# A change to a kernel

A Trainium2 kernel in Tile. Each change is traced through the code before it is run; then its result is given, and at the end why.

## The inputs

From the reference program:

~~~python
kernel_name = 'mk_adj_ffn_d2_adj_256_5bc4c6'
~~~

The reference program's inputs, by name, type and shape:

~~~text
x: float32 [128, 64, 256]
adj: float32 [128, 64, 64]
L0_gnn_epsilon: float32 []
L0_gnn_W1: float32 [256, 1024]
L0_gnn_b1: float32 [1024]
L0_gnn_rms_weight: float32 [1024]
L0_gnn_W2: float32 [1024, 256]
L0_gnn_b2: float32 [256]
L0_ffn_gate_w: float32 [64, 256]
L0_ffn_lattice_weights: float32 [64, 256, 256]
L0_ffn_out_w: float32 [256, 256]
L0_ffn_out_b: float32 [256]
L0_ffn_ln_g: float32 [256]
L0_ffn_ln_b: float32 [256]
L1_gnn_W_rel: float32 [256, 256]
L1_gnn_b_rel: float32 [256]
L1_gnn_W_root: float32 [256, 256]
L1_gnn_ln_gamma: float32 [256]
L1_gnn_ln_beta: float32 [256]
L1_ffn_Wg: float32 [256, 8]
L1_ffn_bg: float32 [8]
L1_ffn_bias: float32 [8]
L1_ffn_W1: float32 [8, 256, 512]
L1_ffn_b1: float32 [8, 512]
L1_ffn_W2: float32 [8, 512, 256]
L1_ffn_b2: float32 [8, 256]
~~~

## The kernel

This version passes the check below. Parts that the changes do not touch are left out, as marked.

~~~python
from contextlib import ExitStack
import concourse.bass as bass
import concourse.tile as tile
from concourse import mybir
from concourse.bass import ds, ts
from concourse.masks import make_identity, make_upper_triangular
from concourse._compat import with_exitstack
F32 = mybir.dt.float32
BF16 = mybir.dt.bfloat16
I32 = mybir.dt.int32
U32 = mybir.dt.uint32
ENG = mybir.EngineType
# ... lines 13 to 16 left out
PSUM = bass.MemoryType.PSUM
P = 128
def rows_of(vec, n=P):
    return bass.AP(tensor=vec.tensor, offset=vec.offset, ap=[[0, n], [1, vec.shape[0]]])
class Ops:
    def __init__(self, nc, small, ident, eps):
        self.nc, self.small, self.ident, self.eps = nc, small, ident, eps
    def std(self, out, var, eps, scale=1.0):
        self.nc.scalar.activation(out, var, AF.Sqrt, bias=self.eps[eps], scale=scale)
# ... lines 26 to 49 left out
    def rstd(self, var, eps, out=None):
        if out is None:
            out = self.small.tile([P, var.shape[1]], F32, name="rstd")
        self.nc.scalar.activation(out, var, AF.Ln, bias=self.eps[eps], scale=1.0)
        self.nc.scalar.activation(out, out, AF.Exp, scale=-0.5)
# ... lines 55 to 62 left out
    def transpose(self, pt, x):
        n = x.shape[1]
        for k in range(2):
            for t in range(n):
                self.nc.tensor.transpose(pt[:, k, ts(t, P)], x[:, t, ts(k, P)], self.ident)
def chain(blocks, make, key=None):
    key = key or make.__name__
    def advance(b, n=1):
# ... lines 71 to 73 left out
        for _ in range(n):
            if next(B[key], B) is B:
                break
    return advance
class Router:
    def __init__(self, tc, pool, small, dram, n, D, E, K, T, pg, S, epoch, name, R, likely, halves, total=None, like=None):
        nc = tc.nc
        self.tc, self.nc, self.pool, self.small = tc, nc, pool, small
        self.n, self.D, self.E, self.K, self.T, self.pg, self.S, self.name = n, D, E, K, T, pg, S, name
# ... lines 83 to 91 left out
        self.W = D + 2
        assert T == 2 and epoch == 4 and n % self.EP == 0 and S % pg == 0 and (5 * T * P <= S or S >= n)
        assert self.pages <= 4 * P and self.spare + pg < 2 ** 24
        if like is None:
# ... lines 96 to 101 left out
        self.R = R
# ... lines 103 to 105 left out
        self.total, self.each = total, (1 if total is not None else K)
# ... lines 107 to 114 left out
        if self.J > 1:
            self.nth = self.iota([P, self.J, E], [[1, self.J], [0, E]], 0, "nth")
            self.end, self.delta, self.alloc, self.none = (
                pool.tile([P, E], F32, name=name + x) for x in ("endrow", "delta", "alloc", "none"))
            self.used = pool.tile([P, 1], F32, name=name + "used")
            for t, v in ((self.delta, 0), (self.alloc, 1), (self.used, E), (self.none, 1)):
                nc.gpsimd.memset(t, float(v))
            nc.vector.tensor_scalar(self.end, self.base, float(S), None, op0=ALU.add)
        self.filler = pool.tile([P, pg // P, self.W], F32, name=name + "filler")
        nc.gpsimd.memset(self.filler, 0.0)
        fill_to = self.filler[:, :, D].bitcast(I32)
        if total is None:
            self.answer = dram.tile([n * K, D], F32, name=name + "y")
            nc.gpsimd.iota(fill_to, pattern=[[0, pg // P]], base=n * K, channel_multiplier=0)
        else:
            nc.gpsimd.iota(fill_to, pattern=[[P, pg // P]], base=n, channel_multiplier=1)
            for i in range(2):
                nc.sync.dma_start(out=total[n + i * pg:n + (i + 1) * pg, :].rearrange("(t p) d -> p t d", p=P),
                                  in_=self.filler[:, :, :D])
        self.table = dram.tile([self.spare + (pg if total is None else 2 * pg), self.W], F32, name=name + "x")
        self.taken = None
        self.fill(nc.sync, self.spare)
    def look(self, m):
# ... lines 138 to 144 stand in the diff
        v.tensor_scalar(t, self.map[:, 0, :m], float(self.spare), None, op0=ALU.subtract)
        v.tensor_mul(t, t, self.taken[:, :m])
        v.memset(self.firsts, 0.0)
        v.tensor_scalar(self.firsts[:, :m], t, float(self.spare), None, op0=ALU.add)
        self.full_pages -= m
        if self.total is not None:
            nc, pg, more = self.nc, self.pg, self.pool.tile([P, self.pg // P], I32, name=self.name + "more")
            nc.gpsimd.iota(more, pattern=[[P, pg // P]], base=self.n + pg, channel_multiplier=1)
            self.fill(nc.sync, self.spare + pg)
            with nc.allow_non_contiguous_dma(reason="a column"):
                nc.sync.dma_start(out=self.table[self.spare + pg:self.spare + 2 * pg, self.D:self.D + 1].bitcast(I32)
                                  .rearrange("(t p) d -> p (t d)", p=P), in_=more)
            self.full_pages = -(-(self.K * self.n - self.E * (2 * self.pg - 1) - m * self.pg) // (2 * self.pg)) * 2
    def look_back(self):
        self.seen = self.pool.tile([P, self.E], F32, name=self.name + "seen")
        self.nc.vector.tensor_sub(self.seen, self.run[:, 0, :], self.base)
    def iota(self, shape, pattern, m, name):
        t = self.pool.tile(shape, F32, name=self.name + name)
        i = self.small.tile([P, 320], I32, name="iota", bufs=1)[:, :t.free_size()]
        if len(shape) == 3:
            i = i.rearrange("p (a b) -> p a b", b=shape[2])
        self.nc.gpsimd.iota(i, pattern=pattern, base=0, channel_multiplier=m)
        self.nc.vector.tensor_copy(t, i)
# ... lines 168 to 170 left out
        self.run = counts.tile([P, self.T, self.E], F32, name=self.name + "run")
# ... lines 172 to 174 left out
    def alone(self, ins, group, *others):
        for g in (group, *others):
            self.tc.declare_no_dep(ins, group=self.name + g, reason="disjoint rows")
        self.tc.add_to_no_dep_group(self.name + group, ins)
    def fill(self, engine, row):
# ... lines 180 to 182 left out
        self.alone(i.ins, "fill", "send", "late", "full")
    def choosing(self, logits, B):
        nc, T, E, K, n = self.nc, self.T, self.E, self.K, self.name
# ... lines 186 to 201 left out
        if K > 2:
            marks = self.work.tile([P, T, E], BF16, name=n + "marks")
            B["marks"] = [marks]
            with nc.allow_low_precision("a token's experts differ: each sum is 0 or 1"):
# ... lines 206 to 212 left out
        v, E, S, n = self.nc.vector, self.E, float(self.S), self.name
        t, new, cum = (self.work.tile([P, E], F32, name=n + x, bufs=1) for x in ("t", "new", "cum"))
        run = lambda: self.run[:, 0, :]
# ... lines 216 to 277 left out
        nc, T, K, D, n = self.nc, self.T, self.K, self.D, self.name
# ... lines 279 to 286 left out
        D, d = self.D, b * self.T * P * self.each
# ... lines 288 to 298 left out
    def placing(self, B):
        nc, T, E, K, n = self.nc, self.T, self.E, self.K, self.name
        hot = B["hot"]
        pos, cnt = self.psum[:, 0], self.psum[:, 1]
        run = self.run
        self.run = self.counts.tile([P, T, E], F32, name=n + "run")
# ... lines 305 to 308 left out
        place = self.work.tile([P, T, E], F32, name=n + "place", bufs=1)
        nc.vector.tensor_add(place, pos, run)
        yield
        if self.J > 1:
            over = self.work.tile([P, T, E], F32, name=n + "over", bufs=1)
            nc.vector.tensor_tensor(over, place, self.end.unsqueeze(1).to_broadcast([P, T, E]), op=ALU.is_ge)
# ... lines 315 to 317 left out
            nc.vector.tensor_add(place, place, over)
            yield
        prod = self.work.tile([P, T, K, E], F32, name=n + "prod", bufs=1)
        nc.vector.tensor_mul(prod, hot.rearrange("p t e k -> p t k e"), place.unsqueeze(2).to_broadcast([P, T, K, E]))
# ... lines 322 to 328 left out
    def send(self, row, xs, late, ranks=None, tiles=None):
        groups = ("late", "send") if late else ("send", "late")
# ... lines 331 to 336 left out
    def reply(self, i, x, y):
        d = self.nc.gpsimd.indirect_dma_start(
            out=self.answer[:, :],
            out_offset=bass.IndirectOffsetOnAxis(ap=x[:, self.D:self.D + 1].bitcast(I32), axis=0),
            in_=y, in_offset=None, bounds_check=self.n * self.K - 1, oob_is_err=False)
        self.alone(d.ins, "reply")
        if i >= self.R * self.E:
            self.tc.add_to_no_dep_group(self.name + "last", d.ins)
# ... lines 345 to 351 left out
    def page_table(self, scratch):
# ... lines 353 to 355 left out
        def small(shape, _):
# ... lines 357 to 361 left out
        run, cnt = self.run[:, 0, :], small([E], "cnt")
# ... lines 363 to 379 left out
        if self.taken is not None:
            v.tensor_sub(full, full, self.taken)
        v.tensor_scalar(first, full, float(self.R), None, op0=ALU.min)
# ... lines 383 to 386 left out
        if self.halves:
            ends, upto = small([E], "ends"), small([E], "upto")
            count = small([1], "count")
            v.scalar_tensor_tensor(ends, left, 0.0, part, op0=ALU.is_gt, op1=ALU.subtract)
            v.tensor_tensor_scan(upto, ends, self.zero[:, :E], 0.0, op0=ALU.add, op1=ALU.add)
            v.scalar_tensor_tensor(count, upto[:, E - 1:E], float(self.likely_pages - self.likely_halves),
                                   cum[:, V - 1:V], op0=ALU.add, op1=ALU.max)
        if self.seen is None:
            v.tensor_copy(self.total_pages, count)
        else:
            far = small([1], "far")
            v.scalar_tensor_tensor(cnt, first, -float(pg), self.seen, op0=ALU.mult, op1=ALU.add)
            if self.taken is not None:
# ... lines 400 to 404 left out
        kind, two, three, exp, nth, row, no = (
            small([4], x) for x in ("pkind", "ptwo", "pthree", "pexp", "pnth", "prow", "pno"))
# ... lines 407 to 419 left out
        v.scalar_tensor_tensor(nth, two, float(self.R), nth, op0=ALU.mult, op1=ALU.add)
# ... lines 421 to 424 left out
        if self.taken is not None:
# ... lines 426 to 436 left out
        v.tensor_scalar(no, kind, float(V), None, op0=ALU.is_lt)
# ... lines 438 to 452 left out
    def page_lists(self, scratch):
# ... lines 454 to 461 left out
        run, cnt, full, left, big, half, two, one, row = self.run[:, 0, :], *(small(E) for _ in range(8))
# ... lines 463 to 476 left out
        exp, nth, no = (small(4) for _ in range(3))
        most = small(1)
        for m, (num, step) in enumerate(((two, 2 * pg), (one, pg), (half, 0))):
# ... lines 480 to 482 left out
            elif m == 1:
# ... lines 484 to 511 left out
    def fill_end(self, e, engine, issuer):
        if e % 4 == 0:
            _, self.ends = self.nc.values_load_multi_w_load_instructions(
                self.last[0:1, e:e + 4], engines=[engine], min_val=0, max_val=self.spare - self.pg,
                skip_runtime_bounds_check_because="the rows of an expert end in its chunk")
        self.fill(issuer, self.ends[e % 4])
    def load(self, what, i, engine):
        top = (self.spare, self.E - 1)[what % 2]
        _, v = self.nc.values_load_multi_w_load_instructions(
# ... lines 521 to 523 left out
    def needed(self, n):
        _, (v,) = self.nc.values_load_multi_w_load_instructions(
# ... lines 526 to 528 left out
    def load_first(self, e, engine):
        _, v = self.nc.values_load_multi_w_load_instructions(
            self.firsts[0:1, e:e + 4], engines=[engine], min_val=0, max_val=self.spare,
            skip_runtime_bounds_check_because="a first page, or that of zeros")
        return v
    def fetch_first(self, row, out):
        d = self.nc.sync.dma_start(out=out, in_=self.table[ds(row, self.pg), :].rearrange("(t p) d -> p t d", p=P))
        self.tc.declare_no_dep(d.ins, group=self.name + "late", reason="full pages get no rows")
    def fetch_rows(self, row, out, n):
        self.nc.sync.dma_start(out=out, in_=self.table[ds(row, n), :].rearrange("(t p) d -> p t d", p=min(n, P)))
    def fetch(self, i, row, out, n=None):
        d = self.nc.sync.dma_start(out=out, in_=self.table[ds(row, n or self.pg), :].rearrange("(t p) d -> p t d", p=P))
        if i < self.full_pages:
            self.tc.declare_no_dep(d.ins, group=self.name + "fill", reason="full pages have no filler rows")
            self.tc.add_to_no_dep_group(self.name + "full", d.ins)
def staggered(n, stages, first=0):
    for s in range(first + min(lag for lag, _ in stages), n + max(lag for lag, _ in stages)):
        for lag, f in stages:
            if first <= s - lag < n:
                f(s - lag)
@with_exitstack
def two_layer_gnn_moe_kernel(ctx: ExitStack, tc: tile.TileContext, a: dict, out: bass.AP):
    nc = tc.nc
    x_in, adjT = a["x"], a["adjT"]
    N, D = x_in.shape
    G = adjT.shape[1]
    assert D == 2 * P and 2 * G == P
    KD = D // P
    T = 2
    C = T * P
    NB = N // C
    E0 = a["L0_ffn_lattice_weights"].shape[0]
    H0 = a["L0_gnn_W1"].shape[1]
# ... lines 562 to 568 stand in the diff
    FOLD = 2
    LOOK = 20
    KF = F1 // P
    ctx.enter_context(tc.manual_schedule(engines={ENG.PE, ENG.DVE, ENG.Activation}))
    const = ctx.enter_context(tc.tile_pool(name="const", bufs=1))
    small = ctx.enter_context(tc.tile_pool(name="small", bufs=3))
    counts = ctx.enter_context(tc.tile_pool(name="counts", bufs=3))
    dram = ctx.enter_context(tc.tile_pool(name="dram", bufs=1, space=bass.MemoryType.DRAM))
    ident = const.tile([P, P], F32, name="ident")
    make_identity(nc, ident)
    eps = {}
    for i, v in enumerate((1e-5, 1e-6, 1e-10)):
        eps[v] = const.tile([P, 1], F32, name=f"eps{i}")
        nc.gpsimd.memset(eps[v], v)
    ops = Ops(nc, small, ident, eps)
    def load_rows(pool, name, engine=nc.scalar):
        t = pool.tile([P, a[name].shape[0]], F32, name="r_" + name)
        engine.dma_start(out=t, in_=rows_of(a[name]))
        return t
    def load_columns(pool, name, engine=nc.scalar):
        t = pool.tile([P, a[name].shape[0] // P], F32, name="c_" + name)
        with nc.allow_non_contiguous_dma(reason="small vector"):
            engine.dma_start(out=t, in_=a[name].rearrange("(c p) -> p c", p=P))
        return t
    def load_matrix(pool, name, engine=nc.scalar):
        t = pool.tile([P, a[name].shape[0] // P, a[name].shape[1]], F32, name="m_" + name)
        engine.dma_start(out=t, in_=a[name].rearrange("(k p) f -> p k f", p=P))
        return t
    def row_parts(rest, name):
        part = small.tile([P, D], BF16, name="part", bufs=1)
        out = const.tile([P, D], BF16, name="p_" + name)
# ... lines 600 to 610 left out
    def clear_adjacency(pool, engine):
        for i in range(4):
            at = pool.tile([P, T, P], F32, name=f"at{i}")
            engine.memset(at, 0.0)
            adjacency.append(at)
    def load_adjacency(b):
        at = adjacency[b % 4 - 4]
        for g in range(2):
            nc.sync.dma_start(out=at[g * G:(g + 1) * G, :, g * G:(g + 1) * G],
                              in_=adjT[2 * b * T + g:2 * (b + 1) * T:2].rearrange("t m n -> m t n"))
        return at
    x1_dram = [dram.tile([C, D], F32, name=f"x1_{b}") for b in range(NB)]
    rs1 = const.tile([P, NB, T], F32, name="rs1")
    W = D + 2
    lat_pool = tc.tile_pool(name="lat", bufs=1)
    lat = lat_pool.__enter__().tile([P, E0, KD, D], F32, name="lat")
    lat_w = a["L0_ffn_lattice_weights"].rearrange("e (k p) d -> p e k d", p=P)
    EB = 4
    free = [E0]
    def borrowed():
        free[0] -= EB
        return lat[:, free[0]:free[0] + EB].rearrange("p e k d -> p (e k d)").rearrange("p (c n) -> p c n", n=C)
    w1_view = borrowed()
    w2_view = borrowed()
    hTs = [borrowed(), borrowed()]
    sq = borrowed()
    pair = borrowed()
# ... lines 638 to 643 stand in the diff
        clear_adjacency(c0, nc.gpsimd)
        mean = c0.tile([P, P], F32, name="mean")
        nc.gpsimd.memset(mean, 1.0 / H0)
        route = pmix.tile([P, 2, T, E0], F32, name="route")
        rms_p = pmix.tile([P, C + T * E0], F32, name="rms_p")
        rms_b, pg = rms_p[:, :C], rms_p[:, C:].rearrange("p (t e) -> p t e", e=E0)
        blocks = [dict() for _ in range(NB)]
        def load0(b):
            B = blocks[b]
            B["x"] = x = x_view[:, b % 4 * T:(b % 4 + 1) * T, :]
            nc.sync.dma_start(out=x, in_=by_tile(x_in[ts(b, C), :]))
            B["at"] = load_adjacency(b)
        load0(0)
        epsilon = c0.tile([P, 1], F32, name="epsilon")
        nc.scalar.dma_start(out=epsilon, in_=rows_of(a["L0_gnn_epsilon"]))
        eye = c0.tile([P, P], F32, name="eye")
        nc.scalar.preload_act_table_set("natural_log_exp_and_others")
        w1 = w1_view.rearrange("p c n -> p (c n)").rearrange("p (k f) -> p k f", k=KD)
        nc.sync.dma_start(out=w1, in_=a["L0_gnn_W1"].rearrange("(k p) f -> p k f", p=P))
        b1 = load_columns(c0, "L0_gnn_b1")
        load0(1)
        w2 = w2_view
        late = {}
        def load_late(b):
            if b == 0:
                late["L0_gnn_b2"] = load_rows(c0, "L0_gnn_b2", nc.sync)
                late["rms_w"] = load_columns(c0, "L0_gnn_rms_weight", nc.sync)
                nc.sync.dma_start(out=w2, in_=a["L0_gnn_W2"].rearrange("(k p) f -> p k f", p=P))
                late["gate_wT"] = load_matrix(c0, "L0_ffn_gate_wT", nc.sync)
                for name in ("L0_ffn_out_b", "L1_gnn_b_rel"):
                    late[name] = load_rows(c0, name, nc.sync)
        def split_late(b):
            if b < 3:
                name = ("L0_gnn_b2", "L0_ffn_out_b", "L1_gnn_b_rel")[b]
                late[name] = row_parts(late[name], name)
        def norm_a(b):
            B = blocks[b]
            B["mv"] = ops.stats(B["x"])
        def norm_n(b):
            yield from ops.gathering(blocks[b]["x"], blocks[b], "mv")
# ... lines 684 to 686 left out
        def norm_s(b):
            blocks[b]["rs"] = ops.rstd(blocks[b]["mv"][:, :, 1], 1e-5)
# ... lines 689 to 696 left out
        def aggregate(b):
            B = blocks[b]
            pa = psum.tile([P, KD, C], F32, name="ps")
            for k in range(KD):
                for t in range(T):
                    nc.tensor.matmul(pa[:, k, ts(t, P)], lhsT=B["xn"][:, t, ts(k, P)], rhs=B["at"][:, t, :],
                                     start=True, stop=True)
            B["aggT"] = aggT = pair[:, 4 + b % 2 * KD:4 + (b % 2 + 1) * KD, :]
            nc.scalar.copy(aggT, pa)
        def hidden(b, j):
            B = blocks[b]
            B["ph", j] = ph = ph_pool.tile([P, 2, C], F32, name="ph")
            for c in range(2):
                for k in range(KD):
                    nc.tensor.matmul(ph[:, c, :], lhsT=w1[:, k, ts(2 * j + c, P)], rhs=B["aggT"][:, k, :],
                                     start=(k == 0), stop=(k == KD - 1))
            for c in range(2):
                nc.scalar.activation(sq[:, 2 * j + c, :], ph[:, c, :], AF.Square,
                                     bias=b1[:, 2 * j + c:2 * j + c + 1], scale=1.0)
# ... lines 716 to 721 left out
        def rms(b):
            nc.tensor.matmul(rms_b, lhsT=mean, rhs=sq[:, 0, :], start=True, stop=True)
            blocks[b]["rms"] = ops.rstd(rms_b, 1e-6, work.tile([P, C], F32, name="rms", bufs=1))
            nc.scalar.preload_act_table_set("silu_and_others")
        def scale(b):
            B = blocks[b]
            B["hT"] = hT = hTs[b % 2]
            for c in range(KH):
                nc.vector.scalar_tensor_tensor(hT[:, c, :], B["ph", c // 2][:, c % 2, :], b1[:, c:c + 1], B["rms"],
                                               op0=ALU.add, op1=ALU.mult)
                nc.scalar.activation(hT[:, c, :], hT[:, c, :], AF.Silu, scale=late["rms_w"][:, c:c + 1])
# ... lines 733 to 735 left out
        def project(b, t, lo, hi):
            B = blocks[b]
            if t == 0 and lo == 0:
                B["po"] = psum.tile([P, T, D], F32, name="ps")
                nc.tensor.matmul(B["po"], lhsT=r0.ones, rhs=late["L0_gnn_b2"], start=True, stop=False)
            for c in range(lo, hi):
                nc.tensor.matmul(B["po"][:, t, :], lhsT=B["hT"][:, c, ts(t, P)], rhs=w2[:, c, :],
                                 start=False, stop=(t == T - 1 and c == KH - 1))
        def residual_a(b):
# ... lines 745 to 748 left out
            yield from ops.gathering(x1, B, "mv1")
        def residual_s(b):
            ops.rstd(blocks[b]["mv1"][:, :, 1], 1e-5, rs1[:, b, :])
        def residual_b(b):
# ... lines 753 to 756 left out
            B["xs"] = xs = work.tile([P, T, K0, W], F32, name="xs", bufs=3)
            for t in range(T):
                nc.scalar.activation(xs[:, t, :, :D], x1[:, t, :].unsqueeze(1).to_broadcast([P, K0, D]),
                                     AF.Identity, bias=nm[:, t:t + 1], scale=rs[:, t:t + 1])
            nc.sync.dma_start(out=by_tile(x1_dram[b]), in_=x1)
        def turn(b):
            B = blocks[b]
            pt = psum.tile([P, KD, C], F32, name="ps")
            ops.transpose(pt, B["xs"][:, :, 0, :])
            B["xn1T"] = xn1T = work.tile([P, KD, C], F32, name="xn1T", bufs=1)
            nc.scalar.copy(xn1T, pt)
        def gate(b):
            B = blocks[b]
            for t in range(T):
                for k in range(KD):
                    nc.tensor.matmul(pg[:, t, :], lhsT=B["xn1T"][:, k, ts(t, P)], rhs=late["gate_wT"][:, k, :],
                                     start=(k == 0), stop=(k == KD - 1))
        def choose(b):
            yield from r0.choosing(pg, blocks[b])
        def weigh(b):
            B = blocks[b]
            B["w"] = r0.weigh(b, B["top"], B["xs"])
        def count(b):
            r0.count(blocks[b]["marks"])
        def normalize(b):
            yield from r0.normalize(*blocks[b]["w"])
        def slots(b):
            yield from r0.placing(blocks[b])
        def place(b):
            send(b, 0)
            if b == READY - 1:
                r0.look_back()
            if b == LOOK:
                r0.look(EARLY)
        def send(b, k):
            B = blocks[b]
            r0.release(k, *B["w"], B["xs"])
            r0.send(B["row"], B["xs"], b > LOOK, (k,))
        def load_lattice(b):
            n = free[0] // 16
# ... lines 797 to 802 stand in the diff
        norm_e(0)
        for _ in norm_b(0):
# ... lines 805 to 811 stand in the diff
        r0.begin(counts, work, route)
        H, R, Q, V, S, Y = (chain(blocks, f) for f in (choose, residual_a, square_sum, normalize, slots, scale))
        M, X = (rest(chain(blocks, f)) for f in (norm_n, norm_b))
        L, U = (chain(blocks, lambda b, half=half: r0.keep_books(b, half), ("books", half)) for half in range(2))
        staggered(NB, (
            (0, lambda b: hidden(b, 0)),
            (0, lambda b: hidden(b, 1)),
            (2, R),
            (-2, lambda b: load0(b) if b > 1 else None),
            (3, H),
            (2, R),
            (3, H),
            (2, R),
            (3, H),
            (2, R),
            (3, H),
            (2, R),
            (2, residual_s),
            (3, weigh),
            (-1, M),
            (3, H),
            (-1, M),
            (4, lambda b: send(b, 2)),
            (3, L),
            (-1, M),
            (3, L),
            (-1, M),
            (-1, rest(norm_s)),
            (3, H),
            (0, lambda b: hidden(b, 2)),
            (0, lambda b: hidden(b, 3)),
            (2, residual_b),
            (3, L),
            (-1, rest(norm_e)),
            (3, L),
            (4, lambda b: send(b, 3)),
            (3, H),
            (3, L),
            (-1, X),
            (3, U),
# ... lines 852 to 857 stand in the diff
            (3, V),
            (3, U),
# ... lines 860 to 866 stand in the diff
            (2, turn),
            (3, S),
            (0, Q),
            (3, S),
            (0, Q),
            (4, lambda b: send(b, 5)),
            (0, rms),
            (3, S),
            (3, S),
            (3, S),
            (3, S),
# ... lines 878 to 883 stand in the diff
            (3, S),
            (0, Y),
            (3, place),
            (0, Y),
            (0, Y),
            (0, Y),
            (0, Y),
# ... lines 891 to 914 stand in the diff
            r0.fetch_first(late["row"][e % 4], early[e // 2][:, e % 2:e % 2 + 1, :])
        def flip_early(j):
            pt = pt_pool.tile([P, KD, C], F32, name="pt")
            for q in range(2):
                for k in range(KD):
                    nc.tensor.transpose(pt[:, k, ts(q, P)], early[j][:, q, ts(k, P)], ident)
            xTs[j] = xT = et.tile([P, KD, C], F32, name="pxT")
            nc.scalar.copy(xT, pt)
        def apply_early(j):
            py = py_pool.tile([P, 2, D], F32, name="py")
            for q in range(2):
                for k in range(KD):
                    nc.tensor.matmul(py[:, q, :], lhsT=xTs[j][:, k, ts(q, P)], rhs=lat[:, 2 * j + q, k, :],
                                     start=(k == 0), stop=(k == KD - 1))
            for q in range(2):
# ... lines 930 to 938 stand in the diff
        npair = (r0.pages + 1) // 2
# ... lines 940 to 946 stand in the diff
            if 8 <= j < 14:
                name, v = (("ln_g", "L0_ffn_ln_g"), ("ln_b", "L0_ffn_ln_b"), ("gamma", "L1_gnn_ln_gamma"),
                           ("beta", "L1_gnn_ln_beta"), ("bg", "L1_ffn_bg"), ("gbias", "L1_ffn_bias"))[j - 8]
                with nc.allow_non_contiguous_dma(reason="small vector"):
                    nc.scalar.dma_start(out=over[name], in_=a[v].rearrange("(c p) -> p c", p=P) if j in (10, 11)
                                        else rows_of(a[v]))
            if j == 18:
                nc.vector.tensor_add(over["bg"], over["bg"], over["gbias"])
        def fetch(j):
# ... lines 956 to 962 stand in the diff
                    q, h = i // 2, i % 2 * P // 2
                    r0.fetch_rows(regs["row"][i], px[h:h + P // 2, q:q + 1, :], P // 2)
# ... lines 965 to 971 stand in the diff
            Q = pairs[j]
            pt = pt_pool.tile([P, KD, C], F32, name="pt")
            n = Q["n"]
            for q in range(n):
# ... lines 976 to 987 stand in the diff
                    nc.scalar.copy(xT[:, :, 3 * h * P // 2:3 * h * P // 2 + P // 2],
                                   pt[:, :, q * P + h * P // 2:q * P + h * P // 2 + P // 2])
        def apply(j):
# ... lines 991 to 997 stand in the diff
            for q in range(n):
                for h in range(parts):
                    e = regs["e"][2 * q + h if parts == 2 else (2 * j + q) % 4]
                    for k in range(KD):
                        nc.tensor.matmul(py[:, q, :], lhsT=xT[q][:, k, ts(h, P)] if parts == 2 else xT[:, k, ts(q, P)],
                                         rhs=lat[:, ds(e, 1), k, :].rearrange("p o d -> p (o d)"),
                                         start=(h + k == 0), stop=(h == parts - 1 and k == KD - 1))
            for q in range(n):
                nc.vector.tensor_scalar(px[:, q, :D], py[:, q, :], px[:, q, D + 1:D + 2], None, op0=ALU.mult)
                r0.reply(2 * j + q, px[:, q, :], px[:, q, :D])
        stages = ((-12, fetch), (0, apply),
                  (-2, lambda j: flip(j) if j < 4 or j >= npair else None),
                  (-3, lambda j: flip(j) if 4 <= j < npair else None))
        def run(order, *more):
            order = tuple(order)
            staggered(len(order), [*((lag, lambda n, f=f: f(order[n])) for lag, f in stages), *more])
        usual = r0.likely_pages // 2
        likely = (r0.likely_pages + E0 // 8) // 4 * 2
        ends = npair + r0.likely_halves // 4
# ... lines 1017 to 1024 stand in the diff
            run((*range(usual, likely), *range(ends, len(pairs))))
            with tc.If(r0.needed(2 * likely)):
                run(range(likely, npair))
                nc.sync.dma_start(out=wait, in_=r0.answer[0:1, 0:4])
    lat_pool.__exit__(None, None, None)
    keep = ctx.enter_context(tc.tile_pool(name="keep", bufs=1, side="right", reuse_waits="tile"))
    fw1 = a["L1_ffn_W1b1"]
    F1W = fw1.shape[2]
    fw2 = keep.tile([P, E1, KF, D], F32, name="fw2")
    wx = ctx.enter_context(tc.tile_pool(name="wx1", bufs=2, side="right", reuse_waits="tile"))
    PG = 2 * P
    ND, NS, NH = N // P // 2, 2 * E1, E1
    lists = dict(double=(0, 0, 2 * ND), single=(2, 2 * ND, NS), half=(4, 2 * ND + NS, NH))
    pages = {i: dict(n=2) for i in range(-FIRST, 2 * ND + NS)}
    pages.update({2 * ND + NS + i: dict(n=1) for i in range(NH)})
    regs = {}
    def listed(i):
        for m, (what, first, n) in enumerate(lists.values()):
            if i < first + n:
                i = i - first if m else i // 2
                return what, i, i % 4 == 0 or i == r1.likely[m]
    def load1(i, e):
        Q = pages[i]
        Q["w"] = w = wx.tile([P, F1W], F32, name="pw", bufs=3)
        nc.sync.dma_start(out=w, in_=fw1[ds(e, 1)].rearrange("o p f -> p (o f)"))
        Q["b2"] = b2 = wx.tile([P, D], F32, name="pb2", bufs=4)
        nc.sync.dma_start(out=b2, in_=a["L1_ffn_b2"][ds(e, 1), :].to_broadcast([P, D]))
    def fetch1(i):
        Q = pages[i]
# ... lines 1054 to 1057 left out
        if what == 0:
            Q["x4"] = wx.tile([P, 4, W], F32, name="px4", bufs=3)
            Q["x"] = Q["x4"][:, :2, :]
        else:
            Q["x"] = wx.tile([P, 2, W], F32, name="px", bufs=4)
        if i < 0:
            if i == -FIRST:
                regs["first"] = r1.load_first(0, ENG.SP)
            r1.fetch_first(regs["first"][i + FIRST], Q["x"])
            load1(i, i + FIRST)
            return
        if new:
            regs["row", what], regs["esp", what] = r1.load(what, m, ENG.SP), r1.load(what + 1, m, ENG.SP)
# ... lines 1071 to 1076 left out
    def flip1(i):
        Q = pages[i]
        pt, n = Q["pt"](0), Q["n"]
        ops.transpose(pt, Q["x"][:, :n, :])
        Q["xT"] = xT = wx.tile([P, KD, PG], F32, name="pxT")
        nc.scalar.copy(xT[:, :, :n * P], pt[:, :, :n * P])
    def products(i, c0):
        Q = pages[i]
        m = Q["n"] * P
        for c in range(c0, c0 + Q["group"]):
            Q["up", c] = Q["ph"](c)
        for c in range(c0, c0 + Q["group"]):
            for k in range(KD):
                nc.tensor.matmul(Q["up", c][:, :m], lhsT=Q["w"][:, k * F1 + c * P:k * F1 + (c + 1) * P],
                                 rhs=Q["xT"][:, k, :m], start=(k == 0), stop=(k == KD - 1))
    def bend(i, c0):
        Q = pages[i]
        m = Q["n"] * P
        if c0 == 0:
            Q["hid"] = wx.tile([P, KF, PG], F32, name="phid")
        for c in range(c0, c0 + Q["group"]):
            nc.scalar.activation(Q["hid"][:, c, :m], Q["up", c][:, :m], AF.Relu,
                                 bias=Q["w"][:, KD * F1 + c:KD * F1 + c + 1], scale=1.0)
# ... lines 1100 to 1103 left out
    def down(i, e, tiles=(0, 1)):
        Q = pages[i]
        tiles = tiles[:Q["n"]]
        if 0 in tiles:
            Q["py"] = Q["py"](0)
        py = Q["py"]
        for t in tiles:
            for c in range(KF):
                nc.tensor.matmul(py[:, t, :], lhsT=Q["hid"][:, c, ts(t, P)],
                                 rhs=fw2[:, ds(e, 1), c, :].rearrange("p o d -> p (o d)"),
                                 start=(c == 0), stop=(c == KF - 1))
    def share(i):
        Q = pages[i]
        n = Q["n"]
        Q["p"] = p = wx.tile([P, 2], F32, name="p")
# ... lines 1119 to 1122 left out
    def gather(i):
        Q = pages[i]
        y, n = Q["x"], Q["n"]
        nc.vector.tensor_add(y[:, :n, :D], Q["py"][:, :n, :], Q["b2"].unsqueeze(1).to_broadcast([P, n, D]))
    def weight(i):
        Q = pages[i]
# ... lines 1129 to 1132 left out
        Q = pages[i]
        for t in range(Q["n"]):
            r1.add(i // 2 * 2 if 0 <= i < 2 * ND else i, Q["x"][:, t, :], Q["x"][:, t, :D])
    with tc.tile_pool(name="c3", bufs=1, reuse_waits="tile") as c3, \
            tc.tile_pool(name="work3", bufs=2, reuse_waits="tile") as work, \
            tc.tile_pool(name="ps3", bufs=3, space=PSUM, reuse_waits="tile") as psum, \
            tc.tile_pool(name="po3", bufs=1, space=PSUM, reuse_waits="tile") as po_pool, \
            tc.tile_pool(name="pm3", bufs=1, space=PSUM, reuse_waits="tile") as pmix:
# ... lines 1141 to 1146 left out
        blocks = [dict() for _ in range(NB)]
        pg = pmix.tile([P, T, E1], F32, name="pg")
        r1.begin(counts, work, pmix.tile([P, 2, T, E1], F32, name="pos"))
        def load_y(b):
            B = blocks[b]
            B["y"] = y = work.tile([P, T, K0, D], F32, name="y", bufs=4)
            for t in range(T):
                d = nc.sync.dma_start(out=y[:, t],
                                      in_=r0.answer[ts(b * T + t, P * K0), :].rearrange("(p k) d -> p k d", k=K0))
# ... lines 1156 to 1167 left out
        def mixture(b):
            B = blocks[b]
            pt = psum.tile([P, KD, C], F32, name="ps")
            for t in range(T):
                for k in range(KD):
                    for i in range(B["n"]):
                        nc.tensor.matmul(pt[:, k, ts(t, P)], lhsT=B["y"][:, t, i, ts(k, P)], rhs=ident,
                                         start=(i == 0), stop=(i == B["n"] - 1), is_transpose=True)
            B["accT"] = accT = work.tile([P, KD, C], F32, name="accT")
            nc.scalar.copy(accT, pt)
        def out_proj(b):
            B = blocks[b]
            B["pp"] = pp = po_pool.tile([P, T, D], F32, name="po")
            nc.tensor.matmul(pp, lhsT=r1.ones, rhs=late["L0_ffn_out_b"], start=True, stop=False)
            for t in range(T):
                for k in range(KD):
                    nc.tensor.matmul(pp[:, t, :], lhsT=B["accT"][:, k, ts(t, P)], rhs=out_wT[:, k, :],
                                     start=False, stop=(t == T - 1 and k == KD - 1))
        def fold(b):
            B = blocks[b]
            B["n"] = K0
            if b >= WHOLE:
                B["n"] = n = K0 - FOLD
                y = B["y"]
                nc.vector.tensor_add(y[:, :, :FOLD], y[:, :, :FOLD], y[:, :, n:])
        def output(b):
# ... lines 1194 to 1199 left out
            yield from ops.gathering(h, B, "mvh")
            mv = B["mvh"]
            rs = ops.spread(mv)
# ... lines 1203 to 1214 left out
            yield from ops.gathering(x2, B, "mv2")
            mv = B["mv2"]
            std = small.tile([P, 2, T], F32, name="std2")
            ops.std(std[:, 0, :], mv[:, :, 1], 1e-5)
            ops.std(std[:, 1, :], mv[:, :, 1], 1e-10, 1.0 + 1e-5)
# ... lines 1220 to 1230 left out
            for t in range(T):
                nc.scalar.activation(hn[:, t, :], x2[:, t, :], AF.Identity, bias=nms[:, 1, t:t + 1],
                                     scale=both[:, 1, t:t + 1])
            B["s"] = sm = work.tile([P, T, D], F32, name="s", bufs=3)
            for t in range(T):
                nc.scalar.activation(sm[:, t, :], x2[:, t, :], AF.Identity, bias=nms[:, 0, t:t + 1],
                                     scale=both[:, 0, t:t + 1])
# ... lines 1238 to 1241 left out
        def flip_h(b):
            B = blocks[b]
            pt = psum.tile([P, KD, C], F32, name="ps")
            ops.transpose(pt, B["hn"])
            B["hT"] = hT = work.tile([P, KD, C], F32, name="hT", bufs=1)
            for k in range(KD):
                nc.scalar.activation(hT[:, k, :], pt[:, k, :], AF.Identity, bias=beta[:, k:k + 1], scale=gamma[:, k:k + 1])
        def neighbours(b):
            B = blocks[b]
            pz = po_pool.tile([P, T, D], F32, name="pz")
            for t in range(T):
                for k in range(KD):
                    nc.tensor.matmul(pz[:, t, :], lhsT=B["hT"][:, k, ts(t, P)], rhs=w_rel[:, k, :],
                                     start=(k == 0), stop=(k == KD - 1))
            B["z"] = z = work.tile([P, T, D], F32, name="z", bufs=1)
            nc.scalar.copy(z, pz)
        def convolve_a(b):
            B = blocks[b]
            B["pc"] = pc = po_pool.tile([P, T, D], F32, name="pc")
            nc.tensor.matmul(pc, lhsT=r1.ones, rhs=late["L1_gnn_b_rel"], start=True, stop=False)
            for t in range(T):
                for k in range(KD):
                    nc.tensor.matmul(pc[:, t, :], lhsT=B["hT"][:, k, ts(t, P)], rhs=w_root[:, k, :],
# ... lines 1265 to 1270 left out
        def residual(b):
# ... lines 1272 to 1274 left out
            nc.sync.dma_start(out=by_tile(out[ts(b, C), :]), in_=x3)
            yield
            yield from ops.gathering(x3, B, "mv3")
            std = ops.spread(B["mv3"])
# ... lines 1279 to 1285 left out
            B["xs"] = xs = work.tile([P, T, 2, W], F32, name="xs", bufs=4)
            for t in range(T):
                nc.scalar.activation(xs[:, t, :, :D], x3[:, t, :].unsqueeze(1).to_broadcast([P, 2, D]),
                                     AF.Identity, bias=nm[:, t:t + 1], scale=rs[:, t:t + 1])
            yield
        def flip3(b):
            pt = psum.tile([P, KD, C], F32, name="ps")
            ops.transpose(pt, blocks[b]["xs"][:, :, 0, :])
            blocks[b]["xn3T"] = xT = work.tile([P, KD, C], F32, name="xn3T", bufs=1)
            nc.scalar.copy(xT, pt)
        def gate1(b):
            B = blocks[b]
            for t in range(T):
                for k in range(KD):
                    nc.tensor.matmul(pg[:, t, :], lhsT=B["xn3T"][:, k, ts(t, P)], rhs=wg[:, k, :],
# ... lines 1301 to 1316 left out
        def place1(b):
            for i in range(4 if b >= NB - 2 else 1):
                send1(b, i)
            if b == NB // 2:
                r1.look(FIRST)
        def send1(b, i):
# ... lines 1323 to 1325 left out
            r1.send(B["row"], B["xs"], b > NB // 2, (k,), (t,))
        A, H, R, S = (chain(blocks, f) for f in (output, choice, residual, slots))
        def places_of(i):
            def half(c):
                if c % 2 == 0:
                    pages[i]["two"] = (po_pool.tile([P, T, D], F32, name="po") if c % 4 == 2 else
                                       psum.tile([P, KD, C], F32, name="ps"))
                return pages[i]["two"][:, c % 2, :]
            pages[i].update(pt=lambda c: psum.tile([P, KD, C], F32, name="ps"), ph=half, group=2,
                            py=lambda c: po_pool.tile([P, T, D], F32, name=("pz", "pc")[i % 2]))
        def ahead(*work):
            def do(b):
                for n, f in work:
                    if n == b - NB:
# ... lines 1340 to 1343 left out
        in_order = tc.manual_schedule(engines={ENG.SP})
        in_order.__enter__()
        usual = NB - 2
        staggered(NB, (
# ... lines 1348 to 1350 left out
            (1, lambda b: flip_h(b) if b >= usual else None),
# ... lines 1352 to 1361 left out
            (4, lambda b: send1(b, 1) if b < NB - 2 else None),
# ... lines 1363 to 1371 left out
            (1, lambda b: flip_h(b) if b < usual else None),
# ... lines 1373 to 1384 left out
            (4, lambda b: send1(b, 2) if b < NB - 2 else None),
# ... lines 1386 to 1394 left out
            (4, lambda b: send1(b, 3) if b < NB - 2 else None),
# ... lines 1396 to 1430 left out
    with tc.tile_pool(name="pt4", bufs=2, space=PSUM, reuse_waits="tile") as pt_pool, \
            tc.tile_pool(name="ph4", bufs=4, space=PSUM, reuse_waits="tile") as ph_pool, \
            tc.tile_pool(name="py4", bufs=2, space=PSUM, reuse_waits="tile") as py_pool:
        def places_in(i):
            pages[i].update(group=1, pt=lambda c: pt_pool.tile([P, KD, PG], F32, name="pt"),
                            ph=lambda c: ph_pool.tile([P, PG], F32, name="ph"),
                            py=lambda c: py_pool.tile([P, 2, D], F32, name="py"))
        def finish(i):
            if i >= 0:
                what, m, new = listed(i)
                if i < E1:
                    r1.fill_end(i, ENG.Activation, nc.scalar)
                if new and not (what == 0 and i % 2):
                    regs["e", what] = r1.load(what + 1, m, ENG.PE)
# ... lines 1445 to 1455 left out
        def run(order):
            order = tuple(order)
            staggered(len(order), [(lag, lambda n, f=f: f(order[n]))
# ... lines 1459 to 1463 left out
        order = [*range(-2, 0), *span("double", 0, doubles)]
# ... lines 1465 to 1469 left out
def kernel(**inputs):
# ... lines 1471 to 1474 left out
    B, G, D = host["x"].shape
    host["x"] = host["x"].reshape(B * G, D)
    host["adjT"] = host.pop("adj").transpose(0, 2, 1)
    host["L0_gnn_epsilon"] = host["L0_gnn_epsilon"].reshape(1)
    host["L0_ffn_gate_wT"] = host.pop("L0_ffn_gate_w").T
    host["L0_ffn_out_wT"] = host.pop("L0_ffn_out_w").T
    w1, b1 = host.pop("L1_ffn_W1"), host.pop("L1_ffn_b1")
    E, _, F = w1.shape
# ... lines 1483 to 1496 left out
~~~

## The check

Each version is built for the chip and then run in the instruction-level simulator with its race detector on. The run must end, and the outputs must be finite and agree with the reference within bounds. A version can fail by a data race, a semaphore race, a deadlock, NaN or inf, wrong values, a read of memory that it has not written, or a refusal by the build. The simulator fills memory that was never written with NaN and refuses most reads of bytes that still belong to an earlier tile. Tile gives a tile its slot at its first write; tiles of one tag take their slots in the order in which the code first writes them, while other ready work may be reordered; a deadlock over slots is found when the kernel is built.

## Change 1, to the kernel above

~~~diff
--- before.py
+++ after.py
@@ -138,7 +138,7 @@
         v = self.nc.vector
         self.taken = self.pool.tile([P, self.E], F32, name=self.name + "taken")
         self.firsts = self.pool.tile([P, -(-m // 4) * 4], I32, name=self.name + "firsts")
-        t = self.small.tile([P, m], F32, name=self.name + "look")
+        t = self.small.tile([P, m], F32, name=self.name + "look", bufs=1)
         v.memset(self.taken, 0.0)
         v.tensor_sub(t, self.run[:, 0, :m], self.base[:, :m])
         v.tensor_scalar(self.taken[:, :m], t, float(self.pg), None, op0=ALU.is_ge)
@@ -562,7 +562,9 @@
     KH = H0 // P
     K0 = 6
     E1, F1, _ = a["L1_ffn_W2"].shape
-    EARLY = 12
+    EARLY = 24
+    HELD = 12
+    SPACE = 18880
     READY = 12
     WHOLE = 8
     FIRST = 4
@@ -638,6 +640,7 @@
     x_view = borrowed()
     with tc.tile_pool(name="c0", bufs=1) as c0, \
             tc.tile_pool(name="work0", bufs=2) as work, \
+            tc.tile_pool(name="held0", bufs=1) as held_pool, \
             tc.tile_pool(name="ph0", bufs=4, space=PSUM) as ph_pool, \
             tc.tile_pool(name="ps0", bufs=2, space=PSUM) as psum, \
             tc.tile_pool(name="pm0", bufs=1, space=PSUM) as pmix:
@@ -797,6 +800,39 @@
             if 8 <= b < 24:
                 nc.vector.memset(lat[:1, (b - 8) * n, 0, :1], 0.0)
                 nc.sync.dma_start(out=lat[:, (b - 8) * n:(b - 7) * n], in_=lat_w[:, (b - 8) * n:(b - 7) * n])
+        held, turned, made = {}, {}, {}
+        def fetch_held(b):
+            if LOOK + 2 <= b < LOOK + 2 + HELD // 4:
+                e = 4 * (b - LOOK - 2)
+                rows = r0.load_first(e, ENG.SP)
+                for i in range(4):
+                    j, q = (e + i) // 2, i % 2
+                    if q == 0:
+                        held[j] = held_pool.tile([P, 2, W], F32, name=f"held{j}")
+                    r0.fetch_first(rows[i], held[j][:, q:q + 1, :])
+        def flip_held(j):
+            pt = ph_pool.tile([P, KD, C], F32, name="ph")
+            ops.transpose(pt, held[j])
+            turned[j] = lat[:, free[0] - 4 + j % 4]
+            nc.scalar.copy(turned[j], pt)
+        def apply_held(j):
+            made[j] = py = ph_pool.tile([P, 2, D], F32, name="ph")
+            for q in range(2):
+                for k in range(KD):
+                    nc.tensor.matmul(py[:, q, :], lhsT=turned[j][:, k, ts(q, P)], rhs=lat[:, 2 * j + q, k, :],
+                                     start=(k == 0), stop=(k == KD - 1))
+        def scale_held(j):
+            for q in range(2):
+                x = held[j][:, q, :]
+                nc.scalar.activation(x[:, :D], made[j][:, q, :], AF.Identity, scale=x[:, D + 1:D + 2])
+        def work_held(place):
+            calls = {("a", 0): "f0 f1 m0 m1", ("d", 0): "s0 s1 f2 f3 m2", ("b", 1): "m3 s2", ("c", 1): "s3 f4 f5 m4",
+                     ("d", 1): "s4 m5", ("a", 2): "s5"}
+            kinds = dict(f=flip_held, m=apply_held, s=scale_held)
+            def run_calls(b):
+                for c in calls.get((place, b - NB + 4), "").split():
+                    kinds[c[0]](int(c[1:]))
+            return 4, run_calls
         norm_a(0)
         norm_s(0)
         nc.vector.tensor_scalar(eye, ident, epsilon, None, op0=ALU.mult)
@@ -805,7 +841,7 @@
             pass
         aggregate(0)
         rest = lambda f: lambda b: f(b) if b else None
-        r0 = Router(tc, const, small, dram, N, D, E0, K0, T, P, 14 * P, 4, "r0", 5, ((K0 * N // P - EARLY) // 4 * 4 + 4, E0 // 2 - 4), True)
+        r0 = Router(tc, const, small, dram, N, D, E0, K0, T, P, 14 * P, 4, "r0", 5, (K0 * N // P - EARLY + 2, E0 // 2 - 4), True)
         r1 = Router(tc, const, small, dram, N, D, E1, 2, T, 2 * P, N, 4, "r1", 1,
                     (N // P // 2 - E1 // 2, E1 // 4, E1 - 1), True, total=out, like=r0)
         assert W == r0.W
@@ -852,6 +888,7 @@
             (-1, X),
             (0, split_late),
             (1, lambda b: project(b, 0, 0, 4)),
+            work_held("a"),
             (3, U),
             (4, lambda b: send(b, 4)),
             (3, U),
@@ -860,7 +897,9 @@
             (3, V),
             (3, U),
             (0, Q),
+            work_held("b"),
             (3, count),
+            work_held("c"),
             (-1, rest(aggregate)),
             (-1, load_late),
             (1, lambda b: project(b, 0, 4, KH)),
@@ -878,6 +917,7 @@
             (3, S),
             (1, lambda b: project(b, 1, 0, KH)),
             (2, gate),
+            work_held("d"),
             (0, Y),
             (3, S),
             (0, Y),
@@ -891,24 +931,28 @@
             (3, lambda b: send(b, 1)),
             (0, Y),
             (1, load_lattice),
+            (3, fetch_held),
         ))
+        for j in range(HELD // 2):
+            for q in range(2):
+                r0.reply(0, held[j][:, q, :], held[j][:, q, :D])
         r0.page_table(sq.rearrange("p c n -> p (c n)"))
         n = free[0] // 16
-        nc.sync.dma_start(out=lat[:, 16 * n:free[0]], in_=lat_w[:, 16 * n:free[0]])
-        for i in (0, 5, 2, 3, 1, 6, 4):
-            e = E0 - EB * (i + 1)
+        for i in (0, 5, 2, 3, 1, 6, None, 4):
+            e = 16 * n if i is None else E0 - EB * (i + 1)
             nc.sync.dma_start(out=lat[:, e:e + EB], in_=lat_w[:, e:e + EB])
-    with tc.tile_pool(name="e0", bufs=1, reuse_waits="tile") as ex, \
-            tc.tile_pool(name="e1", bufs=4, side="right", reuse_waits="tile") as et, \
+    with tc.tile_pool(name="e1", bufs=4, reuse_waits="tile") as et, \
+            tc.tile_pool(name="e0", bufs=1, reuse_waits="tile") as ex, \
             tc.tile_pool(name="ept", bufs=4, space=PSUM, reuse_waits="tile") as pt_pool, \
             tc.tile_pool(name="epy", bufs=4, space=PSUM, reuse_waits="tile") as py_pool:
-        early = {}
-        for j in (0, 3, 2, 1, None, 4, 5):
-            if j is None:
-                ex.tile([P, 1008], F32, name="space")
-            else:
-                early[j] = ex.tile([P, 2, W], F32, name=f"early{j}")
-        xTs = {}
+        early, xTs = {}, {}
+        def take_early(j):
+            if HELD == 2 * j:
+                ex.tile([P, SPACE // 4], F32, name="space")
+                late["early"] = ex.tile([P, (EARLY - HELD) // 2, 2, W], F32, name="early")
+            early[j] = late["early"][:, j - HELD // 2]
+        for j in range(HELD // 2, EARLY // 2):
+            take_early(j)
         def fetch_early(e):
             if e % 4 == 0:
                 late["row"] = r0.load_first(e, ENG.SP)
@@ -930,9 +974,9 @@
                 px = early[j][:, q, :]
                 nc.vector.tensor_scalar(px[:, :D], py[:, q, :], px[:, D + 1:D + 2], None, op0=ALU.mult)
                 r0.reply(0, px, px[:, :D])
-        for e in range(EARLY):
+        for e in range(HELD, EARLY):
             fetch_early(e)
-        staggered(EARLY // 2, ((-2, flip_early), (0, apply_early)))
+        staggered(EARLY // 2, ((-2, flip_early), (0, apply_early)), HELD // 2)
     with tc.tile_pool(name="wx0", bufs=3, reuse_waits="tile") as wx, \
             tc.tile_pool(name="pt1", bufs=4, space=PSUM, reuse_waits="tile") as pt_pool, \
             tc.tile_pool(name="py1", bufs=4, space=PSUM, reuse_waits="tile") as py_pool:
@@ -940,7 +984,11 @@
         pairs = [dict(n=min(2, r0.pages - 2 * j), parts=1) for j in range(npair)]
         pairs += [dict(n=2, parts=2) for j in range(E0 // 4)]
         regs = {}
-        ring = [wx.tile([P, KD, C], F32, name="pxT", bufs=5)]
+        ring = [wx.tile([P, KD, C], F32, name="pxT", bufs=4)]
+        RINGS = (9, "pxa"), (16, "pxb"), (7, "pxc")
+        rows_of_pair = {n: [wx.tile([P, 2, W], F32, name=n, bufs=m)] for m, n in (RINGS[0], RINGS[2], RINGS[1])}
+        place = [(n, m) for m, n in RINGS for _ in range(m)]
+        asked = [0]
         over = dict(ln_g=r0.map.rearrange("p j e -> p (j e)")[:, :D], ln_b=r0.nth.rearrange("p j e -> p (j e)")[:, :D],
                     gamma=r0.end[:, :KD], beta=r0.delta[:, :KD], bg=r0.alloc[:, :E1], gbias=r0.none[:, :E1])
         def load_vectors(j):
@@ -956,7 +1004,9 @@
             Q = pairs[j]
             if j % 2 == 0 and 12 <= j < 12 + 2 * E0:
                 r0.fill_end((j - 12) // 2, ENG.SP, nc.sync)
-            Q["px"] = px = wx.tile([P, 2, W], F32, name="px", bufs=31)
+            n, m = place[asked[0] % len(place)]
+            asked[0] += 1
+            Q["px"] = px = rows_of_pair[n].pop() if rows_of_pair[n] else wx.tile([P, 2, W], F32, name=n, bufs=m)
             if j >= npair:
                 regs["row"] = r0.load(2, 4 * (j - npair), ENG.SP)
                 for i in range(4):
@@ -965,7 +1015,7 @@
                 return
             for q in range(Q["n"]):
                 i = 2 * j + q
-                if i % 4 == 0:
+                if i % 4 == 0 or i == 2 * usual:
                     regs["row"] = r0.load(0, i, ENG.SP)
                 r0.fetch(i, regs["row"][i % 4], px[:, q:q + 1, :])
         def flip(j):
@@ -976,12 +1026,12 @@
                 for k in range(KD):
                     nc.tensor.transpose(pt[:, k, ts(q, P)], Q["px"][:, q, ts(k, P)], ident)
             if Q["parts"] == 1:
-                Q["xT"] = xT = ring.pop() if ring else wx.tile([P, KD, C], F32, name="pxT", bufs=5)
+                Q["xT"] = xT = ring.pop() if ring else wx.tile([P, KD, C], F32, name="pxT", bufs=4)
                 nc.scalar.copy(xT[:, :, :n * P], pt[:, :, :n * P])
                 return
             Q["xT"] = []
             for q in range(n):
-                xT = wx.tile([P, KD, C], F32, name="pxT", bufs=5)
+                xT = wx.tile([P, KD, C], F32, name="pxT", bufs=4)
                 Q["xT"].append(xT)
                 nc.vector.memset(xT[:, :, P // 2:P + P // 2], 0.0)
                 for h in (0, 1):
@@ -991,7 +1041,7 @@
             Q = pairs[j]
             if Q["parts"] == 2:
                 regs["e"] = r0.load(3, 4 * (j - npair), ENG.PE)
-            elif j % 2 == 0:
+            elif j % 2 == 0 or j == usual:
                 regs["e"] = r0.load(1, 2 * j, ENG.PE)
             py = py_pool.tile([P, 2, D], F32, name="py")
             px, xT, n, parts = Q["px"], Q["xT"], Q["n"], Q["parts"]
@@ -1017,8 +1067,9 @@
         mixed = []
         for j in range(usual):
             mixed.append(j)
-            if (usual - 1 - j) % 4 == 0 and (usual - 1 - j) // 4 < ends - npair:
-                mixed.append(ends - 1 - (usual - 1 - j) // 4)
+            n, r = divmod(usual // 2 * 2 - 1 - j, 4)
+            if r == 0 and 0 <= n < ends - npair:
+                mixed.append(ends - 1 - n)
         run(mixed, (0, load_vectors))
         wait = const.tile([1, 4], F32, name="wait")
         with tc.If(r0.needed(2 * usual)):
~~~

### Trace

1. The hunks, in order.
- `look`: temp `t` gets `bufs=1`.
- Constants: `EARLY` 12 to 24, new `HELD = 12` and `SPACE = 18880`.
- New SBUF pool `held0`.
- New `fetch_held`, `flip_held`, `apply_held`, `scale_held`, `work_held`: tiles `held0..5`, PSUM tag `ph`, and `lat` entries just below `free[0]`.
- r0's likely page count changes.
- Stage list: `work_held` at four places and `fetch_held` at lag 3.
- After the loop: twelve replies. The load of the leftover `lat` entries moves near the end.
- e0/e1 pools: order, side and the shape of `early`.
- wx0: `pxT` 5 to 4, and `px` 31 split into tags 9+16+7. Register loads are added at `2 * usual` and `usual`, and `mixed` changes.

2. Sizes. `pages <= 4 * P`, K0 = 6 and the block-24 stages suggest N = 8192 and NB = 32. Seven borrows of 4 entries leave `free[0]` = E0 - 28. With E0 = 64 that is 36, so n = 2 and the leftover is `lat[:, 32:36]`, exactly EB entries. The new list item `None` gives e = 32 and `e:e + EB` = 32:36, the old span. These sizes are inferred; the printed constants agree with them.

3. Are first pages complete when fetched? `place(20)` is lag 3, trip 23, and calls `look(24)`. Block 20's sends k = 2..5 are lag 4, trip 24, and its k = 1 is in trip 23. `fetch_held` acts at b = 22, 23, 24, trips 25, 26, 27. So all "send" writes are traced first, and `fetch_first` only drops the group "late". Block 21's sends are `b > LOOK`, hence late, and write rows beyond a page counted full by `is_ge pg`. An expert not taken reads the zeros page at `spare`. Filler writes are not exempted either.

4. Late sends traced after the fetch: do they overwrite rows being read? The fetch joins no group, so those sends keep their dependency on it. The rows are also disjoint. Loads at e = 0, 4, 8 and later 12, 16, 20 stay inside `firsts`, now 24 wide. `look` slices `[:, :24]` of 64 columns.

5. PSUM slots of `ph`. `hidden` is lag 0, last in trip 31. `work_held` is lag 4, and key 0 means b = 28, trip 32. So the four banks have only `scale(31)` readers left, all traced in trip 31. Allocation order: f0 f1 m0 m1 fill four. f2, f3 take the banks freed by the copies of f0, f1. s0 and s1 precede m2 and m3. s2 and s3 precede f4, f5, m4, and s4 precedes m5. PE order f0 f1 m0 m1 f2 f3 m2 m3 f4 f5 m4 m5 never waits on an ACT item that follows it. Trip 34 holds s5, inside the last trip (35). Each tile is 2 x 256 fp32 = 2 KiB, one bank, so each matmul output stays inside one bank, as the Trainium skill (PSUM) requires. Each q, k group in `apply_held` closes before the next q opens, so a clear of written bits hits no open sum.

6. `turned[j] = lat[:, 32 + j % 4]`. Does anything load or read it meanwhile? `load_lattice` covers 0..31 for b = 8..23, and borrowed views start at 36. f4 rewrites entry 32 after m0 read it, a tracked reuse, and entry 33 likewise after m1. Weights for m0..m5 are entries 0..11, loaded by block 13. The DMA onto 32:36 is traced after all of it. Shape [P, 2, 256] matches the copy.

7. `scale_held` reads column 257 and PSUM and writes columns 0..255 of the same row; column 256 keeps the destination. Operands are legal on ACT: fp32, SBUF output. Replies come after trip 35, so after s5, and the gpsimd DMA reads SBUF only. Pool exit follows.

8. e0: `take_early(6)` meets `HELD == 2 * j` and creates `early` with six pairs; j = 7..11 take slices 1..5. `staggered(12, ..., 6)` runs s = 4..11, flips 6..11 and applies 6..11. Entries read are 12..23, loaded by block 19. Fetches e = 12..23 write every slice first.

9. Odd `usual`. Likely pages = 384 - 24 + 2 = 362, so usual = 181, likely = 370 // 4 * 2 = 184. Half pairs overwrite `regs["row"]` and `regs["e"]`, so none may come between an even j and the odd j that reuses them. `180 - 1 - j` divisible by 4 gives j = 179, 175, ..., 155: seven, all odd; j = 180 gives n = -1 and is skipped. `ends - npair` = 28 // 4 = 7, matching. The next full pair is even and reloads.

10. Inside the If, j = 181 starts at i = 362, where i % 4 = 2. Does `load(0, 362)` return entries so that index 2 is 362? The deciding lines 521-523 are left out. The r1 side prints the same usage: `new` is also set at `i == r1.likely[m]`, one likely value being `E1 - 1`, not a multiple of 4. That is consistent with a load rounded to four, but lines 521-523 alone would settle it. For PE the guard `j == usual` matches. The next run starts at 184, 368 being a multiple of 4.

11. `pxT` with 4 slots. After `apply(s)`, flips for s+2 (half) or s+3 (full) are traced. Three full pairs hold 3. One half among s+1..s+3 holds 4. In `mixed` halves are five positions apart. In the second run full pairs precede halves, and two consecutive halves hold 4, since a half at s+3 is not yet flipped. No five are live, so the apply frees a slot before the next flip.

12. The px rings: 9 turns of `pxa`, 16 of `pxb`, 7 of `pxc`, then the same cycle again. A slot returns 32 fetches later, against a life of about 12 steps.

13. Space in wx0: 31 x 2064 + 5 x 2048 = 74224 bytes before, 32 x 2064 + 4 x 2048 = 74240 after, so 16 more before padding. `firsts` grows 48 bytes and the `look` temp falls from 3 x 48 to 96 bytes. Net growth is about nothing. In phase 0 `held0` adds 6 x 2064 = 12384 bytes beside `lat` at 131072 and `xs` at 37152; the total cannot be formed from the printed lines. e0 plus e1 is 8192 + 18880 + 12384 = 39456, less than wx0.

14. Weighing. No race, slot cycle or unwritten read was found. The riskiest new access is the fetch of first pages in trips 25..27 while sends continue; the ordering against "send" and the full-page count close it. Remaining doubts are the phase-0 space total and the rounding in `load`. The forecast is that the version passes.

Verdict before the run: it passes the check (chance of passing: 73 in 100).

### Result

The version passed the check.

## Why change 1 passed

A near version failed with a data race:

~~~text
RaceCondition: Single-core race (core 0)
WRITE(r0y_220) without proper synchronization with prior op WRITE(r0y_220) that updates DMASW3_49 to 1456, but this WRITE only waited on DMASW3_49 >= 1440. Both are SDMA packets (numbered per (queue, engine) ring, over the whole run, in the order their producers registered them): prior is packet #723 on SWDGE queue 0 (qPoolDynamic) engine 0; current is packet #724 on SWDGE queue 0 (qPoolDynamic) engine 0: same ring (engine 0), but no packet from #723 up to (not including) #724 carries DMB or WB, and a bit on the later packet itself orders nothing before it. Remedy: DMB or WB on the earlier pac [cut]
[cut]
~~~

From that version to this one:

~~~diff
--- before.py
+++ after.py
@@ -1068,6 +1068,7 @@
         for j in range(usual):
             mixed.append(j)
-            if (usual - 1 - j) % 4 == 0 and (usual - 1 - j) // 4 < ends - npair:
-                mixed.append(ends - 1 - (usual - 1 - j) // 4)
+            n, r = divmod(usual // 2 * 2 - 1 - j, 4)
+            if r == 0 and 0 <= n < ends - npair:
+                mixed.append(ends - 1 - n)
         run(mixed, (0, load_vectors))
         wait = const.tile([1, 4], F32, name="wait")
~~~

Cutting `mixed` at an odd `usual` is the easiest place to break. By the sizes the constants imply, likely pages are 384 - 24 + 2 = 362 and `usual` is 181. Among full pairs, `fetch` fills `regs["row"]` only for an even one (or at `i == 2 * usual`), and the odd pair reuses entries 2 and 3. `apply` does the same with `regs["e"]`. A half pair overwrites both, so it may not come between an even pair and the odd pair that reuses its entries.

The near version tests `(usual - 1 - j) % 4 == 0`, which puts the seven halves after j = 180, 176, ..., 156. After the lower six, the next odd pair takes its rows and experts from the half list. It fetches again from the starting rows that entries 2 and 3 gave the half pair, so where those rows hold tokens it replies to the same rows of `r0.answer`. `reply` puts each scatter in the group "reply" through `alone`, so no wait is added for rows that two of them share. The message shows this kind of conflict: two writes of `r0y_220`, the second having waited for 1440 where the first completes at 1456. It does not name the pairs.

`divmod(usual // 2 * 2 - 1 - j, 4)` moves the halves to j = 179, 175, ..., 155, all odd. Deciding rule, from the code: no overwrite of shared registers between an even pair and its odd partner, because unordered replies rely on distinct rows.

On a chip. No chip run of this version is shown, and a pass in the simulator leaves that open.

The trace in hindsight. The forecast was right. Step 9 decided it: it named the overwrite of `regs["row"]` and `regs["e"]` and recounted seven odd positions. One clause of step 11 is false: with a half pair at s+3 only two `pxT` tiles are held, because that half is not yet flipped; four are held with a half at s+1 or s+2, so its bound of four stands. Step 14 ranked the fetch of first pages as the riskiest access, while the near run broke at the insertion that step 9 closed. Step 2 inferred N and E0; step 10 rested on the left-out body of `load`, and step 13 left the phase-0 space total open. The pass shows that the kernel fits. The inserted reloads at `2 * usual` and `usual` act only inside the `needed` blocks, and whether the simulator's data entered those is not shown.

To carry over. When a page count changes parity, list by hand where other work is interleaved and check that it never falls between an iteration that loads shared registers and the one that reuses them. Where scatters are declared independent, a stale index can surface as a write race.
